# A change to a kernel

A Trainium2 kernel in raw Bass. Each change is traced through the code before it is run; then its result is given, and at the end why.

## The inputs

From the reference program:

~~~python
kernel_name = 'mk_flamingo_gated_d2_seqx_r8_71bb53'
~~~

The reference program's inputs, by name, type and shape:

~~~text
x: float32 [16, 64, 512]
ctx_1024: float32 [16, 64, 128]
_lenS2: int32 [16]
mask_SxS2_ff0: float32 [64, 64]
g_xattn: float32 [2]
g_ffn: float32 [2]
L0_xattn_L_sy: float32 [64, 64]
L0_xattn_L_gy_w: float32 [64, 128]
L0_xattn_L_gy_b: float32 [64]
L0_xattn_L_yy_w: float32 [512, 64]
L0_xattn_L_yy_b: float32 [512]
L0_xattn_L_ys: float32 [256, 512]
L0_xattn_L_ss: float32 [256, 64]
L0_xattn_L_gs_w: float32 [256, 128]
L0_xattn_L_gs_b: float32 [256]
L0_xattn_Wa_s: float32 [64, 64]
L0_xattn_Wa_h: float32 [64, 128]
L0_xattn_ba: float32 [64]
L0_xattn_conv_w: float32 [10, 1, 101]
L0_xattn_Wa_f: float32 [64, 10]
L0_xattn_va: float32 [64]
L0_ffn_gate_w: float32 [16, 512]
L0_ffn_bias: float32 [16]
L0_ffn_Wg: float32 [16, 256, 512]
L0_ffn_Wu: float32 [16, 256, 512]
L0_ffn_Wd: float32 [16, 512, 256]
L0_ffn_Sg: float32 [256, 512]
L0_ffn_Su: float32 [256, 512]
L0_ffn_Sd: float32 [512, 256]
L1_ffn_gate_w: float32 [16, 512]
L1_ffn_w_gate_up: float32 [16, 256, 512]
L1_ffn_w_down: float32 [16, 512, 128]
L1_ffn_shared_w_gate_up: float32 [1024, 512]
L1_ffn_shared_w_down: float32 [512, 512]
~~~

## The kernel

This version passes the check below. Parts that the changes do not touch are left out, as marked.

~~~python
from contextlib import ExitStack
import numpy as np
import concourse.bass as bass
from concourse import mybir
ALU = mybir.AluOpType
ACT = mybir.ActivationFunctionType
AX = mybir.AxisListType
F32 = mybir.dt.float32
F16 = mybir.dt.float16
BF16 = mybir.dt.bfloat16
I32 = mybir.dt.int32
U32 = mybir.dt.uint32
P = 128
B, L, H = 16, 64, 512
T, D, HS = 64, 128, 64
A, FCH, KW = 64, 10, 101
NTOK = B * L
NT = NTOK // P
HC = H // P
PAD = 13
KWP = KW + 2 * PAD
NU = T // 2
UA = 12
CHUNKS = [(0, 6), (6, 12), (12, 22), (22, 32)]
E = 16
G, R, HD = 8, 4, 16
EPS = 1e-5
PSCALE = 1024.0
class Moe:
    def __init__(self, tag, inter, top, shared):
        self.tag, self.I, self.K, self.shared = tag, inter, top, shared
        self.IC = inter // P
        self.NB = NTOK * top // P + E - 1
        assert self.NB % 4 == 3
class Turn:
    def __init__(self, j, c):
        self.j, self.c = j, c
        self.par, self.slot = c % 2, c % 4
        self.n = 4 * j + c
        self.h = 2 * j + c // 2
        self.q = j + c // 4
    def next(self, d=1):
        return Turn(self.j, self.c + d)
MOES = [Moe("f0", 256, 4, 1), Moe("f1", 128, 2, 2)]
NEG = -1e30
# ... lines 46 to 68 left out
def build(nc, a, out, stage):
    _, where = constants()
    with ExitStack() as ctx:
        def sb(name, shape, dt=F32):
            return ctx.enter_context(nc.sbuf_tensor(name, shape, dt))
        def ps(name, shape=(P, 512)):
            return ctx.enter_context(nc.psum_tensor(name, list(shape), F32))
        def sem(name):
            return ctx.enter_context(nc.semaphore(name))
        bank = [ps(f"bank{i}") for i in range(8)]
        const = sb("const", [P, sum(n for _, n in where.values())])
        def cn(name, rows=P):
            at, n = where[name]
            return const[0:rows, at:at + n]
        ident = cn("ident")
# ... lines 84 to 100 left out
        wasT = sb("wasT", [HS, 2, A])
# ... lines 102 to 106 left out
        lgyT = sb("lgyT", [D, HS])
        lsyT = sb("lsyT", [HS, HS])
# ... lines 109 to 114 left out
        toepA = toep_w[:, 0:2048].bitcast(BF16)
        toepB = toep_w[:, 2048:4096].bitcast(BF16)
        ctx3 = sb("ctx3", [P, 3, 8 * D], BF16)
        comb_d = nc.dram_tensor("comb_d", [P + T, A], F32).ap()
        enc = sb("enc", [P, NU * B])
        pre = region[0:HS, 8192:12288].rearrange("p (l g b) -> p l g b", l=L, g=4)
        ghist = sb("ghist", [D, L, B])
        ctxr = ghist[:, :, :].rearrange("p l b -> p (l b)")
        shist = sb("shist", [HS, L + 1, B])
        prebuf = sb("prebuf", [HS, 4, B])
        s2 = sb("s2", [HS, B])
        c2 = sb("c2", [HS, B])
        al2 = sb("al2", [P, 2, B], F16)
        encloc = sb("encloc", [P, NU * B])
        pact = sb("pact", [P, NU * B])
        th = sb("th", [P, NU * B])
# ... lines 131 to 133 left out
        rinv = sb("rinv", [B, 1])
        pn = sb("pn", [P, 2 * T])
        ae = sb("ae", [P, 2, B], F16)
        enc3 = sb("enc3", [P, 3, NU * B], BF16)
        identb = sb("identb", [P, P], BF16)
        gT = sb("gT", [D, B])
        tg = sb("tg", [HS, 4, B])
        la = sb("la", [HS, B])
        lb = sb("lb", [HS, B])
        tc = sb("tc", [HS, B])
        yg = sb("yg", [HS + 1, NTOK])
# ... lines 145 to 155 left out
        NYG = 8
        yrow = [hidT[:, i // 2, (i % 2) * H:(i % 2 + 1) * H] for i in range(NYG)]
        NBM = MOES[0].NB
        KM = MOES[0].K
# ... lines 160 to 194 left out
        hd = [nc.dram_tensor(f"hid_d{m}", [NTOK, H], F32).ap() for m in range(2)]
        yd = [nc.dram_tensor(f"y_d{m}", [mo.NB * P, H], F32).ap() for m, mo in enumerate(MOES)]
# ... lines 197 to 204 left out
        aT = [x[:, :].rearrange("p (c t) -> p c t", c=4) for x in (enc, th)]
        arec = [sb(f"arec{i}", [P, P]) for i in range(2)]
        attT = region[:, 8192:12288].rearrange("p (r t) -> p r t", r=R)
        RO = bank[2]
        def gate(g):
            return RO[0:HS, 0:B] if g == 3 else RG[0:HS, g * B:(g + 1) * B]
        def loc(u0, u1):
            return bank[0][:, u0 * B:u1 * B] if u0 < UA else bank[7][:, (u0 - UA) * B:(u1 - UA) * B]
        SW, EB, AT, GT, RG = bank[1], bank[3], bank[4], bank[5], bank[6]
        names = """x_in w_in dchain achain  rstd_rdy hid_rdy tr_rdy tr_used pre_mm pre_used toep_mm comb_rdy comb_st toep_in toep_hi toep_rest ctx_hi ctx_rest
        enc_mm enc_used w_ready init_rdy loc_rdy th_rdy al_rdy eb_rdy nmax_rdy p_rdy r_rdy at_rdy ae_rdy
        alT_rdy gt_rdy gT_rdy rg_rdy tg_rdy c2_rdy tc_rdy s_rdy prebuf_rdy ghist_rdy shist_rdy pb_free
        yg_mm yg_rdy y_mm x1_rdy out_done stat_rdy
        qkv_rdy as_mm  smx_rdy am_rdy aexp_rdy at_mm aT_rdy ao_mm ao_used attb_mm att_x""".split()
# ... lines 219 to 224 left out
        WLOADS = [(const[:, :], a["const"]), (ctxT[:, :, :], a["ctxT"]), (ctxP[:, :, :], a["ctxP"]), (lens_i[:, :], a["lens"]),
# ... lines 226 to 232 left out
        NW = len(WLOADS) + 3
        @block.sync
        def _(sp):
            for i in range(NT):
                sp.dma_start(xres[:, i, :], a["x"][i * P:(i + 1) * P, :]).then_inc(s["x_in"], 16)
            for dst, src in WLOADS:
                sp.dma_start(dst, src).then_inc(s["w_in"], 16)
            sp.wait_ge(s["init_rdy"], 1)
            sp.dma_start(convp[:, PAD:PAD + KW], a["convw"]).then_inc(s["w_in"], 16)
            sp.dma_start(va2[0:A, 1:2], a["va"]).then_inc(s["w_in"], 16)
# ... lines 243 to 249 left out
            def mixture(m):
                mo = MOES[m]
                q = lambda n: s[f"{mo.tag}_{n}"]
                for h in range(mo.shared):
                    if m == 0:
                        sp.wait_ge(s["yg_mm"], 1)
                    else:
                        sp.wait_ge(s["f0_o_mm"], 4 + MOES[0].NB)
                    sp.dma_start(wbuf1[h][:, :, :], a[f"s1_{m}"][h]).then_inc(q("sw_in"), 16)
                    sp.dma_start(wbuf2[h][:, :, :], a[f"s2_{m}"][h]).then_inc(q("sw_in"), 16)
                for i in range(NT):
                    sp.wait_ge(s["hid_rdy"], (2 * m + 1) * NT + i + 1)
                    sp.dma_start(hd[m][i * P:(i + 1) * P, :], hid[:, i, :]).then_inc(q("hid_st"), 16)
                sp.wait_ge(q("eb_rdy"), 1)
                sp.wait_ge(q("sh_o"), NT * mo.shared)
                def weights(b):
                    sp.wait_ge(q("o_mm"), b.n + 1)
                    e = sp.value_load(ebi[0:1, bass.ds(b.n, 1)], min_val=0, max_val=E - 1)
                    sp.dma_start(wbuf1[b.slot][:, :, 0:2 * mo.I], a[f"w1_{m}"][bass.ds(e, 1)].rearrange("x p c n -> (x p) c n")).then_inc(q(f"w_in{b.slot}"), 16)
                    sp.dma_start(wbuf2[b.slot][:, 0:mo.IC, :], a[f"w2_{m}"][bass.ds(e, 1)].rearrange("x p c n -> (x p) c n")).then_inc(q(f"w_in{b.slot}"), 16)
                def store(b):
                    sp.wait_ge(q("ob_rdy"), b.n + 2)
                    sp.dma_start(yd[m][bass.ds(b.n * P, P), :], ob[b.par][:, :]).then_inc(q(f"ob_st{b.par}"), 16)
                def step(b, more=True):
                    if more:
                        weights(b.next(3))
                    store(b)
                for c_ in range(3):
                    weights(Turn(0, c_))
                step(Turn(0, 0))
                with sp.Fori(0, (mo.NB - 7) // 4) as j:
                    for c_ in range(1, 5):
                        step(Turn(j, c_))
                for n in range(mo.NB - 6, mo.NB):
                    step(Turn(0, n), more=n + 3 < mo.NB)
# ... lines 285 to 291 left out
        def _(v):
            ch = [0]
            def link(ins):
                ch[0] += 1
                ins.then_inc(s["dchain"], 1)
                v.wait_ge(s["dchain"], ch[0])
# ... lines 298 to 303 left out
            link(v.memset(yg[HS:HS + 1, :], 1.0))
            v.memset(prebuf[:, 0, 0:1], 0.0).then_inc(s["init_rdy"], 1)
            v.memset(ae[:, :, :], 0.0).then_inc(s["alT_rdy"], 1)
            v.memset(toepB[0:T, :], 0.0)
            v.memset(prebuf[:, 1, 0:1], 0.0).then_inc(s["s_rdy"], 1)
            def layernorm_stats():
                for i in range(NT):
                    ins = v.bn_stats(stats[:, i, :], xres[:, i, :])
                link(ins)
                for i in range(NT):
                    ins = v.bn_aggr(mv[:, i, :], stats[:, i, :])
                link(ins)
                v.tensor_scalar(vareps[:, :], mv[:, :, 1], EPS, None, ALU.add).then_inc(s["stat_rdy"], 1)
            def layernorm_apply(n):
                v.wait_ge(s["rstd_rdy"], n)
                if n >= 3:
                    v.wait_ge(s["f0_hid_st"], 16 * NT)
                for i in range(NT):
                    src, dst = xres[:, i, :], hid[:, i, :]
                    if n == 3:
                        src = src.rearrange("p (g r d) -> p g r d", g=G, r=R)
                        dst = dst.rearrange("p (r g d) -> p g r d", g=G, r=R)
                    v.tensor_scalar(dst, src, mv[:, i, 0:1], rstd[:, i:i + 1], ALU.subtract,
                                    ALU.mult).then_inc(s["hid_rdy"], 1)
            def transposed(n):
                for i in range(NT):
                    v.wait_ge(s["tr_rdy"], (n - 1) * NT + i + 1)
                    src = bank[i % 2][:, :].rearrange("p (c t) -> p c t", c=HC)
                    if n == 3:
                        dst = hidT[:, :, :].rearrange("p c t -> p (c t)").rearrange(
                            "p (b c l) -> p c l b", b=B, c=HC)[:, :, i * 8:(i + 1) * 8, :]
                        for c in range(HC):
                            ins = v.tensor_copy(dst[:, c], src[:, c].rearrange("p (l b) -> p l b", b=B))
                        ins.then_inc(s["tr_used"], 1)
                    else:
                        v.tensor_copy(hidT[:, :, i * P:(i + 1) * P], src).then_inc(s["tr_used"], 1)
# ... lines 340 to 350 left out
            link(v.memset(nmax[:, :], 0.0))
            v.tensor_scalar(maskb[:, :], cn("tcount", B), lens_f[:, 0:1], NEG, ALU.is_ge, ALU.mult).then_inc(s["w_ready"], 1)
            for n in range(8):
                g, hf = n // 2, n % 2
                v.wait_ge(s["pre_mm"], n + 1)
                v.tensor_scalar(pre[:, hf * 32:(hf + 1) * 32, g, :],
                                bank[n % 2][0:HS, :].rearrange("p (l b) -> p l b", b=B), gsb[:, g:g + 1],
                                2.0 if g == 2 else 1.0, ALU.add, ALU.mult).then_inc(s["pre_used"], 1)
            v.wait_ge(s["enc_mm"], 1)
            v.tensor_scalar(enc[:, :], bank[2][:, :], bacol[:, 0:1], None, ALU.add).then_inc(s["enc_used"], 1)
            v.wait_ge(s["toep_mm"], 1)
            v.tensor_scalar(comb[0:KWP, :], bank[3][0:KWP, 0:A], 1.0 / PSCALE, None, ALU.mult).then_inc(s["comb_rdy"], 1)
            cflat = ctxP[:, :, :].rearrange("p j d -> p (j d)")
            v.tensor_scalar(cflat, cflat, 1.0 / PSCALE, None, ALU.mult).then_inc(s["ctx_rest"], 1)
            v.wait_ge(s["ctx_hi"], 1)
            v.tensor_tensor(ctxr[:, :], cflat, ctx3[:, 0, :], ALU.subtract).then_inc(s["ctx_rest"], 1)
            v.wait_ge(s["ctx_hi"], 2)
            v.tensor_tensor(ctx3[:, 2, :], ctxr[:, :], ctx3[:, 1, :], ALU.subtract).then_inc(s["ctx_rest"], 1)
            v.tensor_copy(identb[:, :], ident)
            link(v.tensor_copy(enc3[:, 0, :], enc[:, :]))
            link(v.tensor_tensor(encloc[:, :], enc[:, :], enc3[:, 0, :], ALU.subtract))
            link(v.tensor_copy(enc3[:, 1, :], encloc[:, :]))
            v.tensor_tensor(enc3[:, 2, :], encloc[:, :], enc3[:, 1, :], ALU.subtract)
            v.wait_ge(s["toep_hi"], 1)
            v.tensor_tensor(tr_f[T:P, :], tr_f[T:P, :], toepA[T:P, :], ALU.subtract).then_inc(s["toep_rest"], 1)
            v.wait_ge(s["toep_hi"], 2)
            v.tensor_tensor(toepB[T:P, :], tr_f[T:P, :], toepA[T:P, :], ALU.subtract).then_inc(s["toep_rest"], 1)
            base = ch[0]
            PER = 2
            with v.Fori(0, L) as l:
                k = [0]
                def clink(ins):
                    k[0] += 1
                    ins.then_inc(s["dchain"], 1)
                    v.wait_ge(s["dchain"], base + l * PER + k[0])
                v.wait_ge(s["eb_rdy"], l + 1)
                v.tensor_reduce(nmax[:, :], EB[0:B, 0:T], AX.X, ALU.max, negate=True).then_inc(s["nmax_rdy"], 1)
                v.wait_ge(s["p_rdy"], l + 1)
                clink(v.reciprocal(rinv[:, :], psum_e[:, :]))
                v.tensor_scalar(pn[0:B, :].rearrange("p (r t) -> p r t", r=2), prob[:, :].unsqueeze(1).broadcast_to([B, 2, T]),
                                rinv[:, 0:1], PSCALE, ALU.mult, ALU.mult).then_inc(s["r_rdy"], 1)
                v.wait_ge(s["at_rdy"], l + 1)
                v.tensor_copy(al2[:, 0, :], AT[:, 0:B]).then_inc(s["al_rdy"], 1)
                halves = [(slice(h * T, (h + 1) * T), slice(h * 8, (h + 1) * 8)) for h in range(2)]
                for r_, b_ in halves:
                    v.tensor_copy(ae[r_, 0, b_], AT[r_, b_])
                v.wait_ge(s["al_rdy"], 2 * l + 1)
                for r_, b_ in halves:
                    ins = v.tensor_tensor(ae[r_, 1, b_], AT[r_, b_], al2[r_, 0, b_], ALU.subtract)
                ins.then_inc(s["ae_rdy"], 1)
                v.tensor_tensor(al2[:, 1, :], AT[:, 0:B], al2[:, 0, :], ALU.subtract).then_inc(s["al_rdy"], 1)
                v.wait_ge(s["gt_rdy"], l + 1)
                v.wait_ge(s["ghist_rdy"], l + 1)
                v.tensor_reduce(gT[:, :], GT[:, 0:2 * B].rearrange("p (s b) -> p b s", s=2), AX.X,
                                ALU.add).then_inc(s["gT_rdy"], 1)
                v.wait_ge(s["tg_rdy"], 2 * l + 1)
                v.scalar_tensor_tensor(la[:, :], tg[:, 0, :], 1.0, tg[:, 2, :], ALU.add, ALU.mult)
                clink(v.scalar_tensor_tensor(lb[:, :], tg[:, 1, :], 1.0, c2[:, :], ALU.add, ALU.mult))
                v.scalar_tensor_tensor(c2[:, :], lb[:, :], 0.5, la[:, :], ALU.mult, ALU.add).then_inc(s["c2_rdy"], 1)
                v.wait_ge(s["tg_rdy"], 2 * l + 2)
                v.wait_ge(s["tc_rdy"], l + 1)
                v.wait_ge(s["shist_rdy"], l + 1)
                v.scalar_tensor_tensor(s2[:, :], tg[:, 3, :], 1.0, tc[:, :], ALU.add, ALU.mult).then_inc(s["s_rdy"], 1)
                assert k[0] == PER
            ch[0] += L * PER
# ... lines 416 to 422 left out
            def route(m):
                mo = MOES[m]
                K, NB, NK = mo.K, mo.NB, NT * mo.K
# ... lines 426 to 432 left out
                else:
# ... lines 434 to 436 left out
                    v.tensor_tensor(sc2[:, :, :], lg, smax[:, :].unsqueeze(2).broadcast_to([P, NT, E]),
                                    ALU.subtract).then_inc(q("exp_in"), 1)
                    v.wait_ge(q("act_done"), 1)
                    link(v.tensor_reduce(wsum[:, :], sc[:, :, :], AX.X, ALU.add))
# ... lines 441 to 476 left out
                link(v.tensor_reduce(ebf[:, 0:NB], ecmp[:, 0:NB, :], AX.X, ALU.add))
                v.tensor_scalar(ebi[:, 0:NB], ebf[:, 0:NB], float(E - 1), None, ALU.min).then_inc(q("eb_rdy"), 1)
                link(v.scalar_tensor_tensor(place[:, :, :], bstart[:, :].unsqueeze(1).broadcast_to([P, NT, E]), float(P),
                                            cum[:, :, :], ALU.mult, ALU.add))
# ... lines 481 to 503 left out
            def shared(m):
                mo = MOES[m]
                q = lambda n: s[f"{mo.tag}_{n}"]
                N = NT * mo.shared
                def inner(n):
                    p_ = n % 2
                    hb = bank[p_]
                    v.wait_ge(q("sh_th"), n + 1)
                    link(v.scalar_tensor_tensor(ga[p_][:, :], gth[p_][:, :], 1.0, hb[:, 0:256], ALU.add, ALU.mult))
                    v.tensor_tensor(zb[p_][:, :], ga[p_][:, :], hb[:, 256:512], ALU.mult).then_inc(q("sh_z"), 1)
                def outer(n):
                    p_ = n % 2
                    v.wait_ge(q("sh_zt"), n + 1)
                    v.tensor_copy(zT[p_][:, :, :], bank[2][:, 0:256].rearrange("p (c t) -> p c t", c=2)).then_inc(q("sh_ztr"), 1)
                    v.wait_ge(q("sh_o"), n + 1)
                    i = n % NT
                    if n >= NT:
                        v.wait_ge(q("sh_x"), n - NT + 1)
                    v.scalar_tensor_tensor(xres[:, i, :], bank[3 + p_][:, :], halfg[:, 2 + m:3 + m], xres[:, i, :],
                                           ALU.mult, ALU.add).then_inc(q("sh_x"), 1)
# ... lines 524 to 528 left out
            def experts(m):
                mo = MOES[m]
                I, IC = mo.I, mo.IC
                q = lambda n: s[f"{mo.tag}_{n}"]
                base = ch[0]
                def inner(b):
                    v.wait_ge(q("th_rdy"), b.n + 1)
                    v.scalar_tensor_tensor(ga[b.par][:, 0:I], gth[b.par][:, 0:I], 1.0, bank[2 + b.par][:, 0:I], ALU.add,
                                           ALU.mult).then_inc(s["dchain"], 1)
                    v.wait_ge(s["dchain"], base + 1 + b.n)
                    v.tensor_tensor(zb[b.par][:, 0:I], ga[b.par][:, 0:I], bank[2 + b.par][:, I:2 * I], ALU.mult).then_inc(q("z_rdy"), 1)
                def outer(b):
                    v.wait_ge(q("zt_mm"), b.n + 1)
                    v.tensor_copy(zT[b.par][:, 0:IC, :], bank[4][:, 0:I].rearrange("p (c t) -> p c t", c=IC)).then_inc(q("zt_rdy"), 1)
                def step(b, first=False):
                    if not first:
                        outer(b.next(-1))
                    inner(b)
# ... lines 547 to 567 left out
            def attention():
                base = ch[0]
                def scores(n, par):
                    v.wait_ge(s["as_mm"], n + 1)
                    v.wait_ge(s["aexp_rdy"], n + 1)
                    sb_ = bank[par][:, :].rearrange("p (g t) -> p g t", g=G)
                    v.tensor_tensor(sm[par][:, :, :], sb_, amask[:, :].unsqueeze(1).broadcast_to([P, G, T]),
                                    ALU.add).then_inc(s["smx_rdy"], 1)
                    v.wait_ge(s["smx_rdy"], n + 1)
                    v.tensor_reduce(amax[par][:, :], sm[par][:, :, :], AX.X, ALU.max).then_inc(s["dchain"], 1)
                    v.wait_ge(s["dchain"], base + 1 + n)
                    v.tensor_tensor(sm[par][:, :, :], sm[par][:, :, :], amax[par][:, :].unsqueeze(2).broadcast_to([P, G, T]),
                                    ALU.subtract).then_inc(s["am_rdy"], 1)
                def norm(n, par, b, rp):
                    v.wait_ge(s["ao_mm"], n + 5)
                    v.reciprocal(arec[par][:, :], bank[4 + par][:, P:2 * P]).then_inc(s["ao_used"], 1)
                    v.wait_ge(s["ao_used"], 2 * n + 5)
                    dst = attT[:, :, :].rearrange("p r (l b) -> p b r l", b=B)[:, bass.ds(b, 1), 2 * rp:2 * rp + 2, :]
                    v.tensor_tensor(dst, bank[4 + par][:, 0:P].rearrange("p (x r l) -> p x r l", x=1, r=2),
                                    arec[par][:, :].rearrange("p (x r l) -> p x r l", x=1, r=2), ALU.mult).then_inc(s["ao_used"], 1)
                def step(n, q_, b, first=False, last=False):
                    if not last:
                        scores(n, q_ % 2)
                    if not first:
                        norm(n - 2, q_ % 2, b - 1, q_ % 2)
                N = 2 * B
# ... lines 594 to 629 left out
        def _(g):
            def rstds(n):
                g.wait_ge(s["stat_rdy"], n)
                g.tensor_tensor(rstd[:, :], vareps[:, :], cn("half")[:, 0:NT], ALU.pow).then_inc(s["rstd_rdy"], 1)
            g.wait_ge(s["w_in"], 16 * NW)
            rstds(1)
            g.wait_ge(s["pre_used"], 8)
            g.wait_ge(s["init_rdy"], 1)
            g.memset(shist[:, 0, :], 0.0).then_inc(s["shist_rdy"], 1)
            g.wait_ge(s["ctx_rest"], 3)
            g.memset(ghist[:, 0, :], 0.0).then_inc(s["ghist_rdy"], 1)
            g.wait_ge(s["pb_free"], 1)
            g.tensor_copy(prebuf[:, :, :], pre[:, 0, :, :]).then_inc(s["prebuf_rdy"], 1)
            def keep(l):
                g.wait_ge(s["gT_rdy"], l + 1)
                g.tensor_copy(ghist[:, l, :], gT[:, :]).then_inc(s["ghist_rdy"], 1)
                g.wait_ge(s["s_rdy"], l + 2)
                g.tensor_copy(shist[:, l + 1, :], s2[:, :]).then_inc(s["shist_rdy"], 1)
            with g.Fori(0, L - 1) as l:
                g.wait_ge(s["pb_free"], l + 2)
                g.tensor_copy(prebuf[:, :, :], pre[:, l + 1, :, :]).then_inc(s["prebuf_rdy"], 1)
                keep(l)
            keep(L - 1)
# ... lines 653 to 671 left out
                def batch(b, par):
                    g.wait_ge(s["ao_mm"], 2 * b + 2)
                    g.tensor_copy(qb[par][:, :], qT[:, bass.ds(b, 1), :].rearrange("p x y -> p (x y)"))
                    g.tensor_tensor(kb[par][:, :, :], ctxT[:, :, bass.ds(b, 1)].rearrange("p t x -> p x t").broadcast_to([P, G, T]),
                                    cn("gmask").unsqueeze(2).broadcast_to([P, G, T]), ALU.mult)
                    g.tensor_tensor(vb[par][:, :], ctxD[:, bass.ds(b, 1), :].rearrange("p x y -> p (x y)"), cn("vmask"),
                                    ALU.mult).then_inc(s["qkv_rdy"], 1)
# ... lines 679 to 688 left out
        def _(c):
            c.preload_act_table(ACT.Tanh)
            c.wait_ge(s["w_in"], 16 * NW)
            c.activation(gates_g[:, :], gates_g[:, :], ACT.Tanh).then_inc(s["achain"], 1)
            c.wait_ge(s["ctx_rest"], 1)
            c.copy(ctx3[:, 0, :], ctxP[:, :, :].rearrange("p j d -> p (j d)")).then_inc(s["ctx_hi"], 1)
            c.wait_ge(s["ctx_rest"], 2)
            c.copy(ctx3[:, 1, :], ctxr[:, :]).then_inc(s["ctx_hi"], 1)
            c.wait_ge(s["toep_in"], 32)
            c.copy(toepA[:, :], tr_f[:, :]).then_inc(s["toep_hi"], 1)
            c.wait_ge(s["toep_rest"], 1)
            c.copy(toepA[T:P, :], tr_f[T:P, :]).then_inc(s["toep_hi"], 1)
            with c.Fori(0, L) as l:
                for n, (u0, u1) in enumerate(CHUNKS):
                    if u0 in (0, UA):
                        c.wait_ge(s["loc_rdy"], 2 * l + 1 + (u0 == UA))
                    c.activation(th[:, u0 * B:u1 * B], loc(u0, u1), ACT.Tanh).then_inc(s["th_rdy"], 1)
                c.wait_ge(s["nmax_rdy"], l + 1)
                c.activation(prob[:, :], EB[0:B, 0:T], ACT.Exp, bias=nmax[:, 0:1],
                             accum_out=psum_e[:, :]).then_inc(s["p_rdy"], 1)
                c.wait_ge(s["rg_rdy"], 2 * l + 1)
                c.activation(tg[:, 0:3, :], RG[0:HS, 0:3 * B].rearrange("p (g b) -> p g b", g=3), ACT.Tanh,
                             scale=0.5).then_inc(s["tg_rdy"], 1)
                c.wait_ge(s["rg_rdy"], 2 * l + 2)
                c.activation(tg[:, 3, :], RO[0:HS, 0:B], ACT.Tanh, scale=0.5).then_inc(s["tg_rdy"], 1)
                c.wait_ge(s["c2_rdy"], l + 1)
                c.activation(tc[:, :], c2[:, :], ACT.Tanh, scale=0.5).then_inc(s["tc_rdy"], 1)
            for n in range(2):
                c.wait_ge(s["yg_mm"], n + 1)
                c.activation(yg[0:HS, n * 512:(n + 1) * 512], bank[2 + n][0:HS, :], ACT.Tanh,
                             bias=gyb[:, 0:1]).then_inc(s["yg_rdy"], 1)
            def mixture(m):
                mo = MOES[m]
                I = mo.I
                q = lambda n: s[f"{mo.tag}_{n}"]
                lg = bank[6][:, 0:NT * E].rearrange("p (i e) -> p i e", e=E)
                if m == 0:
                    c.wait_ge(q("logit_mm"), 1)
                    c.activation(sc[:, :, :], lg, ACT.Tanh, scale=0.5).then_inc(q("act_done"), 1)
                else:
                    c.wait_ge(q("exp_in"), 1)
                    c.activation(sc[:, :, :], sc2[:, :, :], ACT.Exp).then_inc(q("act_done"), 1)
                for n in range(NT * mo.shared):
                    c.wait_ge(q("sh_mm"), n + 1)
                    if n >= 2:
                        c.wait_ge(q("sh_z"), n - 1)
                    c.activation(gth[n % 2][:, :], bank[n % 2][:, 0:256], ACT.Tanh, scale=0.5).then_inc(q("sh_th"), 1)
                def turned(b):
                    c.wait_ge(q("xt_mm"), b.n + 3)
                    c.copy(xgT[b.par][:, :, :], bank[b.par][:, :].rearrange("p (c t) -> p c t", c=HC)).then_inc(q("xt_rdy"), 1)
                def inner(b):
                    c.wait_ge(q("h_mm"), b.n + 1)
                    c.activation(gth[b.par][:, 0:I], bank[2 + b.par][:, 0:I], ACT.Tanh, scale=0.5).then_inc(q("th_rdy"), 1)
                def out_(b):
                    c.wait_ge(q("o_mm"), b.n + 5)
                    c.wait_ge(q(f"ob_st{b.par}"), 16 * (b.h + 1))
                    c.mul(ob[b.par][:, :], bank[5][:, :], 0.5).then_inc(q("ob_rdy"), 1)
                def step(b, first=False, last=False):
                    if not last:
                        turned(b.next())
                    if not first:
                        out_(b.next(-1))
                    inner(b)
                for par in range(2):
                    c.sem_inc(q(f"ob_st{par}"), 16)
                c.sem_inc(q("ob_rdy"), 1)
                turned(Turn(0, 0))
                step(Turn(0, 0), first=True)
                with c.Fori(0, (mo.NB - 3) // 4) as j:
                    for c_ in range(1, 5):
                        step(Turn(j, c_))
                step(Turn(0, mo.NB - 2))
                step(Turn(0, mo.NB - 1), last=True)
                out_(Turn(0, mo.NB - 1))
            def attention():
                def probs(n, par):
                    c.wait_ge(s["am_rdy"], n + 1)
                    c.activation(ap_[par][:, :], sm[par][:, :, :].rearrange("p g t -> p (g t)"), ACT.Exp).then_inc(s["aexp_rdy"], 1)
                def turned(n, par):
                    c.wait_ge(s["at_mm"], n + 1)
                    c.copy(aT[par][:, :, :], bank[2 + par][:, :].rearrange("p (c t) -> p c t", c=4)).then_inc(s["aT_rdy"], 1)
                def step(n, q_, first=False, last=False):
                    if not last:
                        probs(n, q_ % 2)
                    if not first:
                        turned(n - 1, (q_ + 1) % 2)
                N = 2 * B
# ... lines 776 to 787 left out
        def _(t):
            def turn_hidden(n):
                for i in range(NT):
                    t.wait_ge(s["hid_rdy"], (n - 1) * NT + i + 1)
                    if i >= 2:
                        t.wait_ge(s["tr_used"], (n - 1) * NT + i - 1)
                    for c in range(HC):
                        ins = t.transpose(bank[i % 2][:, c * P:(c + 1) * P], hid[:, i, c * P:(c + 1) * P], ident)
                    ins.then_inc(s["tr_rdy"], 1)
            t.wait_ge(s["w_in"], 16 * NW)
            turn_hidden(1)
            t.wait_ge(s["w_ready"], 1)
            t.wait_ge(s["tr_used"], NT)
            for n in range(8):
# ... lines 802 to 808 left out
            for t2 in range(2):
                ins = t.matmul(bank[2][t2 * A:(t2 + 1) * A, :], wahT[:, :], ctxT[:, 1 - t2:T:2, :], start=True, stop=True)
            ins.then_inc(s["enc_mm"], 1)
            t.matmul(bank[3][0:KWP, 0:A], convp[:, :], wafT[:, :], start=True, stop=True).then_inc(s["toep_mm"], 1)
            t.wait_ge(s["pre_used"], 8)
            t.wait_ge(s["enc_used"], 1)
            t.wait_ge(s["comb_rdy"], 1)
            t.wait_ge(s["ctx_rest"], 3)
            t.wait_ge(s["toep_rest"], 2)
            t.transpose(bank[7][0:B, 0:B], ident[0:B, 0:B], ident[0:B, 0:B]).then_inc(s["pb_free"], 1)
            def locations(us, parts=3, first=0):
                for u in us:
                    w = slice((NU - 1 - u) * P, (NU - u) * P)
                    dst = loc(u, u + 1)
                    if first == 0:
                        t.matmul(dst, toepA[:, w], al2[:, 0, :], start=False, stop=False)
                        ins = t.matmul(dst, toepB[:, w], al2[:, 0, :], start=False, stop=False)
                    if parts == 3:
                        ins = t.matmul(dst, toepA[:, w], al2[:, 1, :], start=False, stop=False)
                return ins
            def state(u0, u1):
                t.matmul(loc(u0, u1).rearrange("p (u b) -> p u b", b=B), wasT[:, :, :].rearrange("p r a -> p (r a)"),
                         s2[:, :].unsqueeze(1).broadcast_to([HS, u1 - u0, B]), start=False, stop=True).then_inc(s["loc_rdy"], 1)
            def encoder(u0, u1):
                for k in range(3):
                    t.matmul(loc(u0, u1), identb[:, :], enc3[:, k, u0 * B:u1 * B], start=(k == 0), stop=False)
            U0, U2 = 9, 27
            t.wait_ge(s["alT_rdy"], 1)
            encoder(0, UA)
            encoder(UA, NU)
            locations(range(0, U2))
            with t.Fori(0, L) as l:
                t.wait_ge(s["prebuf_rdy"], l + 1)
                t.wait_ge(s["s_rdy"], l + 1)
                state(0, UA)
                locations(range(U2, NU))
                state(UA, NU)
                t.matmul(EB[0:B, 0:T], ident[0:B, 0:B], maskb[:, :], start=True, stop=False)
                for n, (u0, u1) in enumerate(CHUNKS):
                    t.wait_ge(s["th_rdy"], 4 * l + n + 1)
                    for u in range(u0, u1):
                        ins = t.matmul(EB[0:B, 2 * u:2 * u + 2], th[:, u * B:(u + 1) * B], va2[:, :], start=False, stop=(u == NU - 1))
                ins.then_inc(s["eb_rdy"], 1)
                t.matmul(RG[0:HS, 0:3 * B], ident[0:HS, 0:HS], prebuf[:, 0:3, :].rearrange("p g b -> p (g b)"), start=True, stop=False)
                t.matmul(RO[0:HS, 0:B], ident[0:HS, 0:HS], prebuf[:, 3, :], start=True, stop=False)
                for g in range(4):
                    ins = t.matmul(gate(g), lss[:, g * HS:(g + 1) * HS], s2[:, :], start=False, stop=False)
                ins.then_inc(s["pb_free"], 1)
                encoder(0, UA)
                t.wait_ge(s["r_rdy"], l + 1)
                t.transpose(AT[:, 0:P], pn[:, :], ident).then_inc(s["at_rdy"], 1)
                encoder(UA, NU)
                t.wait_ge(s["al_rdy"], 2 * l + 1)
                locations(range(0, U0), parts=2)
                t.wait_ge(s["ae_rdy"], l + 1)
                for j in range(8):
                    for k in range(3):
                        ins = t.matmul(GT[:, 0:2 * B].rearrange("p (s b) -> p s b", s=2)[:, :, j:B:8],
                                       ctx3[:, k, j * D:(j + 1) * D], ae[:, :, j:B:8], start=(k == 0), stop=(k == 2))
                ins.then_inc(s["gt_rdy"], 1)
                t.wait_ge(s["al_rdy"], 2 * l + 2)
                locations(range(0, U0), first=2)
                locations(range(U0, UA))
                t.wait_ge(s["gT_rdy"], l + 1)
                for g in range(4):
                    ins = t.matmul(gate(g), lgs[:, g * HS:(g + 1) * HS], gT[:, :], start=False, stop=(g >= 2))
                    if g >= 2:
                        ins.then_inc(s["rg_rdy"], 1)
                locations(range(UA, U2))
            t.wait_ge(s["s_rdy"], L + 1)
            for u0, u1 in ((0, UA), (UA, NU)):
                state(u0, u1)
            t.wait_ge(s["ghist_rdy"], L + 1)
            t.wait_ge(s["shist_rdy"], L)
            for n in range(2):
                t.matmul(bank[2 + n][0:HS, :], lgyT[:, :], ghist[:, n * 32:(n + 1) * 32, :], start=True, stop=False)
                t.matmul(bank[2 + n][0:HS, :], lsyT[:, :], shist[:, n * 32:(n + 1) * 32, :], start=False,
                         stop=True).then_inc(s["yg_mm"], 1)
            for i in range(NT):
                t.wait_ge(s["yg_rdy"], i // 4 + 1)
                if i >= 2:
                    t.wait_ge(s["x1_rdy"], i - 1)
                t.matmul(bank[i % 2][:, :], yg[:, i * P:(i + 1) * P], yyT[:, :], start=True, stop=True).then_inc(s["y_mm"], 1)
            def mixture(m):
                mo = MOES[m]
                I, IC, K, NB = mo.I, mo.IC, mo.K, mo.NB
# ... lines 895 to 901 left out
                def sh_in(n):
                    h, i, p_ = n // NT, n % NT, n % 2
                    t.wait_ge(q("sw_in"), 32 * mo.shared)
                    if n >= 2:
                        t.wait_ge(q("sh_z"), n - 1)
                    for c in range(HC):
                        ins = t.matmul(bank[p_][:, :], hidT[:, c, i * P:(i + 1) * P], wbuf1[h][:, c, :], start=(c == 0),
                                       stop=(c == HC - 1))
                    ins.then_inc(q("sh_mm"), 1)
                def sh_turn(n):
                    t.wait_ge(q("sh_z"), n + 1)
                    if n >= 1:
                        t.wait_ge(q("sh_ztr"), n)
                    for c in range(2):
                        ins = t.transpose(bank[2][:, c * P:(c + 1) * P], zb[n % 2][:, c * P:(c + 1) * P], ident)
                    ins.then_inc(q("sh_zt"), 1)
                def sh_out(n):
                    t.wait_ge(q("sh_ztr"), n + 1)
                    if n >= 2:
                        t.wait_ge(q("sh_x"), n - 1)
                    for c in range(2):
                        ins = t.matmul(bank[3 + n % 2][:, :], zT[n % 2][:, c, :], wbuf2[n // NT][:, c, :], start=(c == 0),
                                       stop=(c == 1))
                    ins.then_inc(q("sh_o"), 1)
                t.wait_ge(q("route_oh"), 1)
                rhs = msum[:, :, :].rearrange("p i e -> p (i e)")
                t.matmul(bank[7][:, 0:NT * E], cn("before"), rhs, start=True, stop=True)
                t.matmul(bank[7][:, NT * E:2 * NT * E], cn("ones"), rhs, start=True, stop=True).then_inc(q("pos_mm"), 1)
                for n in range(NT * K):
                    t.wait_ge(q("hot_rdy"), n + 1)
                    t.matmul(bank[6][:, 0:2 * NB], lowhot[n % 4][:, :], highhot[n % 4][:, :, 0:NB], start=(n == 0),
                             stop=(n == NT * K - 1)).then_inc(q("hot_mm"), 1)
                N = NT * mo.shared
# ... lines 935 to 941 left out
                def turn(b):
                    t.wait_ge(q(f"xg_in{b.par}"), 16 * (b.h + 1))
                    for c in range(HC):
                        ins = t.transpose(bank[b.par][:, c * P:(c + 1) * P], xg[b.par][:, c * P:(c + 1) * P], ident)
                    ins.then_inc(q("xt_mm"), 1)
                def inner(b):
                    t.wait_ge(q(f"w_in{b.slot}"), 32 * (b.q + 1))
                    t.wait_ge(q("xt_rdy"), b.n + 1)
                    for c in range(HC):
                        ins = t.matmul(bank[2 + b.par][:, 0:2 * I], xgT[b.par][:, c, :], wbuf1[b.slot][:, c, 0:2 * I], start=(c == 0),
                                       stop=(c == HC - 1))
                    ins.then_inc(q("h_mm"), 1)
                def zturn(b):
                    t.wait_ge(q("z_rdy"), b.n + 1)
                    for c in range(IC):
                        ins = t.transpose(bank[4][:, c * P:(c + 1) * P], zb[b.par][:, c * P:(c + 1) * P], ident)
                    ins.then_inc(q("zt_mm"), 1)
                def outer(b):
                    t.wait_ge(q("zt_rdy"), b.n + 1)
                    t.wait_ge(q("ob_rdy"), b.n + 1)
                    for c in range(IC):
                        ins = t.matmul(bank[5][:, :], zT[b.par][:, c, :], wbuf2[b.slot][:, c, :], start=(c == 0), stop=(c == IC - 1))
                    ins.then_inc(q("o_mm"), 1)
                def step(b, first=False, last=False):
                    if not last:
                        turn(b.next())
                    if not first:
                        zturn(b.next(-1))
                    inner(b)
                    if not first:
                        outer(b.next(-1))
# ... lines 973 to 983 left out
            def attention():
                def scores(n, par, bpar, b, rp):
                    t.wait_ge(s["qkv_rdy"], b + 1)
                    t.matmul(bank[par][:, :], qb[bpar][:, rp * P:(rp + 1) * P], kb[bpar][:, :, :], start=True,
                             stop=True).then_inc(s["as_mm"], 1)
                def turn(n, par):
                    t.wait_ge(s["aexp_rdy"], n + 3)
                    for c in range(4):
                        ins = t.transpose(bank[2 + par][:, c * P:(c + 1) * P], ap_[par][:, c * P:(c + 1) * P], ident)
                    ins.then_inc(s["at_mm"], 1)
                def values(n, par, bpar):
                    t.wait_ge(s["aT_rdy"], n + 1)
                    t.wait_ge(s["ao_used"], 2 * n + 2)
                    for c in range(4):
                        t.matmul(bank[4 + par][32 * c:32 * c + 32, 0:P], vb[bpar][:, 32 * c:32 * c + 32], aT[par][:, c, :],
                                 start=True, stop=True)
                    for c in range(4):
                        ins = t.matmul(bank[4 + par][32 * c:32 * c + 32, P:2 * P], cn("vmask")[:, 0:32], aT[par][:, c, :],
                                       start=True, stop=True)
                    ins.then_inc(s["ao_mm"], 1)
                def step(n, q_, b, bq, scr=True, trn=True, val=True):
                    if scr:
                        scores(n, q_ % 2, bq % 2, b, q_ % 2)
                    if trn:
                        turn(n - 1, (q_ + 1) % 2)
                    if val:
                        values(n - 2, q_ % 2, (bq + 1) % 2)
                N = 2 * B
# ... lines 1012 to 1033 left out
def up_layout(w):
    n, rows, _ = w.shape
    return w.reshape(n, rows, HC, P).transpose(0, 3, 2, 1)
def down_layout(w):
    n, _, inner = w.shape
    return w.reshape(n, H, inner // P, P).transpose(0, 3, 2, 1)
def kernel(**inp):
# ... lines 1041 to 1080 left out
    aps = {k: nc.dram_tensor("in_" + k, list(x.shape), mybir.dt.from_np(x.dtype), kind="ExternalInput").ap()
           for k, x in arrays.items()}
    out = nc.dram_tensor("out_0", [NTOK, H], F32, kind="ExternalOutput").ap()
# ... lines 1084 to 1087 left out
~~~

## The check

Each version is built for the chip and then run in the instruction-level simulator with its race detector on. The run must end, and the outputs must be finite and agree with the reference within bounds. A version can fail by a data race, a semaphore race, a deadlock, NaN or inf, wrong values, a read of memory that it has not written, or a refusal by the build. The simulator fills memory that was never written with NaN and refuses most reads of bytes that still belong to an earlier tile.

## Change 1, to the kernel above

~~~diff
--- before.py
+++ after.py
@@ -20,8 +20,8 @@
 PAD = 13
 KWP = KW + 2 * PAD
 NU = T // 2
-UA = 12
-CHUNKS = [(0, 6), (6, 12), (12, 22), (22, 32)]
+GROUPS = [(0, 12), (12, 18), (18, 32)]
+CHUNKS = [(0, 6), (6, 12), (12, 18), (18, 25), (25, 32)]
 E = 16
 G, R, HD = 8, 4, 16
 EPS = 1e-5
@@ -115,11 +115,11 @@
         toepA = toep_w[:, 0:2048].bitcast(BF16)
         toepB = toep_w[:, 2048:4096].bitcast(BF16)
         ctx3 = sb("ctx3", [P, 3, 8 * D], BF16)
+        ctxr = sb("ctxr", [P, 8 * D])
         comb_d = nc.dram_tensor("comb_d", [P + T, A], F32).ap()
         enc = sb("enc", [P, NU * B])
         pre = region[0:HS, 8192:12288].rearrange("p (l g b) -> p l g b", l=L, g=4)
         ghist = sb("ghist", [D, L, B])
-        ctxr = ghist[:, :, :].rearrange("p l b -> p (l b)")
         shist = sb("shist", [HS, L + 1, B])
         prebuf = sb("prebuf", [HS, 4, B])
         s2 = sb("s2", [HS, B])
@@ -134,8 +134,6 @@
         rinv = sb("rinv", [B, 1])
         pn = sb("pn", [P, 2 * T])
         ae = sb("ae", [P, 2, B], F16)
-        enc3 = sb("enc3", [P, 3, NU * B], BF16)
-        identb = sb("identb", [P, P], BF16)
         gT = sb("gT", [D, B])
         tg = sb("tg", [HS, 4, B])
         la = sb("la", [HS, B])
@@ -205,14 +203,14 @@
         aT = [x[:, :].rearrange("p (c t) -> p c t", c=4) for x in (enc, th)]
         arec = [sb(f"arec{i}", [P, P]) for i in range(2)]
         attT = region[:, 8192:12288].rearrange("p (r t) -> p r t", r=R)
-        RO = bank[2]
+        def loc(u0, u1):
+            n = max(n for n in range(3) if u0 >= GROUPS[n][0])
+            return bank[(0, 1, 7)[n]][:, (u0 - GROUPS[n][0]) * B:(u1 - GROUPS[n][0]) * B]
+        SW, RO, EB, AT, GT, RG = bank[4][:, 256:256 + B], bank[2], bank[3], bank[4], bank[5], bank[6]
         def gate(g):
             return RO[0:HS, 0:B] if g == 3 else RG[0:HS, g * B:(g + 1) * B]
-        def loc(u0, u1):
-            return bank[0][:, u0 * B:u1 * B] if u0 < UA else bank[7][:, (u0 - UA) * B:(u1 - UA) * B]
-        SW, EB, AT, GT, RG = bank[1], bank[3], bank[4], bank[5], bank[6]
         names = """x_in w_in dchain achain  rstd_rdy hid_rdy tr_rdy tr_used pre_mm pre_used toep_mm comb_rdy comb_st toep_in toep_hi toep_rest ctx_hi ctx_rest
-        enc_mm enc_used w_ready init_rdy loc_rdy th_rdy al_rdy eb_rdy nmax_rdy p_rdy r_rdy at_rdy ae_rdy
+        enc_mm enc_used w_ready init_rdy loc_rdy sw_rdy pact_rdy th_rdy al_rdy eb_rdy nmax_rdy p_rdy r_rdy at_rdy ae_rdy
         alT_rdy gt_rdy gT_rdy rg_rdy tg_rdy c2_rdy tc_rdy s_rdy prebuf_rdy ghist_rdy shist_rdy pb_free
         yg_mm yg_rdy y_mm x1_rdy out_done stat_rdy
         qkv_rdy as_mm  smx_rdy am_rdy aexp_rdy at_mm aT_rdy ao_mm ao_used attb_mm att_x""".split()
@@ -304,7 +302,6 @@
             link(v.memset(yg[HS:HS + 1, :], 1.0))
             v.memset(prebuf[:, 0, 0:1], 0.0).then_inc(s["init_rdy"], 1)
             v.memset(ae[:, :, :], 0.0).then_inc(s["alT_rdy"], 1)
-            v.memset(toepB[0:T, :], 0.0)
             v.memset(prebuf[:, 1, 0:1], 0.0).then_inc(s["s_rdy"], 1)
             def layernorm_stats():
                 for i in range(NT):
@@ -366,23 +363,34 @@
             v.tensor_tensor(ctxr[:, :], cflat, ctx3[:, 0, :], ALU.subtract).then_inc(s["ctx_rest"], 1)
             v.wait_ge(s["ctx_hi"], 2)
             v.tensor_tensor(ctx3[:, 2, :], ctxr[:, :], ctx3[:, 1, :], ALU.subtract).then_inc(s["ctx_rest"], 1)
-            v.tensor_copy(identb[:, :], ident)
-            link(v.tensor_copy(enc3[:, 0, :], enc[:, :]))
-            link(v.tensor_tensor(encloc[:, :], enc[:, :], enc3[:, 0, :], ALU.subtract))
-            link(v.tensor_copy(enc3[:, 1, :], encloc[:, :]))
-            v.tensor_tensor(enc3[:, 2, :], encloc[:, :], enc3[:, 1, :], ALU.subtract)
             v.wait_ge(s["toep_hi"], 1)
             v.tensor_tensor(tr_f[T:P, :], tr_f[T:P, :], toepA[T:P, :], ALU.subtract).then_inc(s["toep_rest"], 1)
             v.wait_ge(s["toep_hi"], 2)
             v.tensor_tensor(toepB[T:P, :], tr_f[T:P, :], toepA[T:P, :], ALU.subtract).then_inc(s["toep_rest"], 1)
+            def encoder_location(n):
+                u0, u1 = GROUPS[n]
+                return v.tensor_tensor(encloc[:, u0 * B:u1 * B], enc[:, u0 * B:u1 * B], loc(u0, u1), ALU.add)
+            v.wait_ge(s["loc_rdy"], 2)
+            link(encoder_location(0))
+            link(encoder_location(1))
             base = ch[0]
-            PER = 2
+            UB = GROUPS[2][0]
+            PER = 5
             with v.Fori(0, L) as l:
                 k = [0]
                 def clink(ins):
                     k[0] += 1
                     ins.then_inc(s["dchain"], 1)
                     v.wait_ge(s["dchain"], base + l * PER + k[0])
+                v.wait_ge(s["sw_rdy"], l + 1)
+                for n, (u0, u1) in enumerate(CHUNKS):
+                    if u0 == UB:
+                        v.wait_ge(s["loc_rdy"], 3 * l + 3)
+                        clink(encoder_location(2))
+                    sl = slice(u0 * B, u1 * B)
+                    v.tensor_tensor(pact[:, sl].rearrange("p (u b) -> p u b", b=B),
+                                    encloc[:, sl].rearrange("p (u b) -> p u b", b=B),
+                                    SW.unsqueeze(1).broadcast_to([P, u1 - u0, B]), ALU.add).then_inc(s["pact_rdy"], 1)
                 v.wait_ge(s["eb_rdy"], l + 1)
                 v.tensor_reduce(nmax[:, :], EB[0:B, 0:T], AX.X, ALU.max, negate=True).then_inc(s["nmax_rdy"], 1)
                 v.wait_ge(s["p_rdy"], l + 1)
@@ -403,10 +411,14 @@
                 v.wait_ge(s["ghist_rdy"], l + 1)
                 v.tensor_reduce(gT[:, :], GT[:, 0:2 * B].rearrange("p (s b) -> p b s", s=2), AX.X,
                                 ALU.add).then_inc(s["gT_rdy"], 1)
+                v.wait_ge(s["loc_rdy"], 3 * l + 4)
+                clink(encoder_location(0))
                 v.wait_ge(s["tg_rdy"], 2 * l + 1)
                 v.scalar_tensor_tensor(la[:, :], tg[:, 0, :], 1.0, tg[:, 2, :], ALU.add, ALU.mult)
                 clink(v.scalar_tensor_tensor(lb[:, :], tg[:, 1, :], 1.0, c2[:, :], ALU.add, ALU.mult))
                 v.scalar_tensor_tensor(c2[:, :], lb[:, :], 0.5, la[:, :], ALU.mult, ALU.add).then_inc(s["c2_rdy"], 1)
+                v.wait_ge(s["loc_rdy"], 3 * l + 5)
+                clink(encoder_location(1))
                 v.wait_ge(s["tg_rdy"], 2 * l + 2)
                 v.wait_ge(s["tc_rdy"], l + 1)
                 v.wait_ge(s["shist_rdy"], l + 1)
@@ -636,7 +648,6 @@
             g.wait_ge(s["pre_used"], 8)
             g.wait_ge(s["init_rdy"], 1)
             g.memset(shist[:, 0, :], 0.0).then_inc(s["shist_rdy"], 1)
-            g.wait_ge(s["ctx_rest"], 3)
             g.memset(ghist[:, 0, :], 0.0).then_inc(s["ghist_rdy"], 1)
             g.wait_ge(s["pb_free"], 1)
             g.tensor_copy(prebuf[:, :, :], pre[:, 0, :, :]).then_inc(s["prebuf_rdy"], 1)
@@ -700,9 +711,8 @@
             c.copy(toepA[T:P, :], tr_f[T:P, :]).then_inc(s["toep_hi"], 1)
             with c.Fori(0, L) as l:
                 for n, (u0, u1) in enumerate(CHUNKS):
-                    if u0 in (0, UA):
-                        c.wait_ge(s["loc_rdy"], 2 * l + 1 + (u0 == UA))
-                    c.activation(th[:, u0 * B:u1 * B], loc(u0, u1), ACT.Tanh).then_inc(s["th_rdy"], 1)
+                    c.wait_ge(s["pact_rdy"], 5 * l + n + 1)
+                    c.activation(th[:, u0 * B:u1 * B], pact[:, u0 * B:u1 * B], ACT.Tanh).then_inc(s["th_rdy"], 1)
                 c.wait_ge(s["nmax_rdy"], l + 1)
                 c.activation(prob[:, :], EB[0:B, 0:T], ACT.Exp, bias=nmax[:, 0:1],
                              accum_out=psum_e[:, :]).then_inc(s["p_rdy"], 1)
@@ -710,7 +720,7 @@
                 c.activation(tg[:, 0:3, :], RG[0:HS, 0:3 * B].rearrange("p (g b) -> p g b", g=3), ACT.Tanh,
                              scale=0.5).then_inc(s["tg_rdy"], 1)
                 c.wait_ge(s["rg_rdy"], 2 * l + 2)
-                c.activation(tg[:, 3, :], RO[0:HS, 0:B], ACT.Tanh, scale=0.5).then_inc(s["tg_rdy"], 1)
+                c.activation(tg[:, 3, :], gate(3), ACT.Tanh, scale=0.5).then_inc(s["tg_rdy"], 1)
                 c.wait_ge(s["c2_rdy"], l + 1)
                 c.activation(tc[:, :], c2[:, :], ACT.Tanh, scale=0.5).then_inc(s["tc_rdy"], 1)
             for n in range(2):
@@ -816,48 +826,42 @@
             t.wait_ge(s["ctx_rest"], 3)
             t.wait_ge(s["toep_rest"], 2)
             t.transpose(bank[7][0:B, 0:B], ident[0:B, 0:B], ident[0:B, 0:B]).then_inc(s["pb_free"], 1)
+            FIRST = [u0 for u0, _ in GROUPS]
             def locations(us, parts=3, first=0):
                 for u in us:
                     w = slice((NU - 1 - u) * P, (NU - u) * P)
                     dst = loc(u, u + 1)
                     if first == 0:
-                        t.matmul(dst, toepA[:, w], al2[:, 0, :], start=False, stop=False)
-                        ins = t.matmul(dst, toepB[:, w], al2[:, 0, :], start=False, stop=False)
+                        t.matmul(dst, toepA[:, w], al2[:, 0, :], start=(u in FIRST), stop=False)
+                        ins = t.matmul(dst, toepB[T:P, w], al2[T:P, 0, :], start=False, stop=False)
                     if parts == 3:
-                        ins = t.matmul(dst, toepA[:, w], al2[:, 1, :], start=False, stop=False)
+                        ins = t.matmul(dst, toepA[:, w], al2[:, 1, :], start=False, stop=(u + 1 in FIRST or u == NU - 1))
                 return ins
-            def state(u0, u1):
-                t.matmul(loc(u0, u1).rearrange("p (u b) -> p u b", b=B), wasT[:, :, :].rearrange("p r a -> p (r a)"),
-                         s2[:, :].unsqueeze(1).broadcast_to([HS, u1 - u0, B]), start=False, stop=True).then_inc(s["loc_rdy"], 1)
-            def encoder(u0, u1):
-                for k in range(3):
-                    t.matmul(loc(u0, u1), identb[:, :], enc3[:, k, u0 * B:u1 * B], start=(k == 0), stop=False)
             U0, U2 = 9, 27
+            (_, UA), (_, UB), _ = GROUPS
             t.wait_ge(s["alT_rdy"], 1)
-            encoder(0, UA)
-            encoder(UA, NU)
-            locations(range(0, U2))
+            locations(range(0, UA)).then_inc(s["loc_rdy"], 1)
+            locations(range(UA, UB)).then_inc(s["loc_rdy"], 1)
+            locations(range(UB, U2))
             with t.Fori(0, L) as l:
                 t.wait_ge(s["prebuf_rdy"], l + 1)
                 t.wait_ge(s["s_rdy"], l + 1)
-                state(0, UA)
-                locations(range(U2, NU))
-                state(UA, NU)
+                t.matmul(SW, wasT[:, :, :].rearrange("p r a -> p (r a)"), s2[:, :], start=True,
+                         stop=True).then_inc(s["sw_rdy"], 1)
+                locations(range(U2, NU)).then_inc(s["loc_rdy"], 1)
                 t.matmul(EB[0:B, 0:T], ident[0:B, 0:B], maskb[:, :], start=True, stop=False)
                 for n, (u0, u1) in enumerate(CHUNKS):
-                    t.wait_ge(s["th_rdy"], 4 * l + n + 1)
+                    t.wait_ge(s["th_rdy"], 5 * l + n + 1)
                     for u in range(u0, u1):
                         ins = t.matmul(EB[0:B, 2 * u:2 * u + 2], th[:, u * B:(u + 1) * B], va2[:, :], start=False, stop=(u == NU - 1))
                 ins.then_inc(s["eb_rdy"], 1)
                 t.matmul(RG[0:HS, 0:3 * B], ident[0:HS, 0:HS], prebuf[:, 0:3, :].rearrange("p g b -> p (g b)"), start=True, stop=False)
-                t.matmul(RO[0:HS, 0:B], ident[0:HS, 0:HS], prebuf[:, 3, :], start=True, stop=False)
+                t.matmul(gate(3), ident[0:HS, 0:HS], prebuf[:, 3, :], start=True, stop=False)
                 for g in range(4):
                     ins = t.matmul(gate(g), lss[:, g * HS:(g + 1) * HS], s2[:, :], start=False, stop=False)
                 ins.then_inc(s["pb_free"], 1)
-                encoder(0, UA)
                 t.wait_ge(s["r_rdy"], l + 1)
                 t.transpose(AT[:, 0:P], pn[:, :], ident).then_inc(s["at_rdy"], 1)
-                encoder(UA, NU)
                 t.wait_ge(s["al_rdy"], 2 * l + 1)
                 locations(range(0, U0), parts=2)
                 t.wait_ge(s["ae_rdy"], l + 1)
@@ -868,18 +872,17 @@
                 ins.then_inc(s["gt_rdy"], 1)
                 t.wait_ge(s["al_rdy"], 2 * l + 2)
                 locations(range(0, U0), first=2)
-                locations(range(U0, UA))
+                locations(range(U0, UA)).then_inc(s["loc_rdy"], 1)
                 t.wait_ge(s["gT_rdy"], l + 1)
                 for g in range(4):
                     ins = t.matmul(gate(g), lgs[:, g * HS:(g + 1) * HS], gT[:, :], start=False, stop=(g >= 2))
                     if g >= 2:
                         ins.then_inc(s["rg_rdy"], 1)
-                locations(range(UA, U2))
-            t.wait_ge(s["s_rdy"], L + 1)
-            for u0, u1 in ((0, UA), (UA, NU)):
-                state(u0, u1)
+                locations(range(UA, UB)).then_inc(s["loc_rdy"], 1)
+                locations(range(UB, U2))
+            locations(range(U2, NU))
             t.wait_ge(s["ghist_rdy"], L + 1)
-            t.wait_ge(s["shist_rdy"], L)
+            t.wait_ge(s["shist_rdy"], L + 1)
             for n in range(2):
                 t.matmul(bank[2 + n][0:HS, :], lgyT[:, :], ghist[:, n * 32:(n + 1) * 32, :], start=True, stop=False)
                 t.matmul(bank[2 + n][0:HS, :], lsyT[:, :], shist[:, n * 32:(n + 1) * 32, :], start=False,
~~~

### Trace

1. Diff, in order:
   - `UA` becomes `GROUPS` (0-12, 12-18, 18-32), and `CHUNKS` goes from four to five.
   - `ctxr` gets its own [128, 1024] fp32 buffer in place of the `ghist` alias; `enc3` and `identb` go.
   - `loc` maps groups to banks 0, 1, 7. `SW` moves to columns 256-271 of bank 4.
   - Semaphores `sw_rdy` and `pact_rdy` are new.
   - The memset of `toepB[0:T]` goes.
   - Vector forms `encloc` = enc + location and `pact` = encloc + SW. `PER` goes from 2 to 5.
   - GpSimd loses its `ctx_rest` wait.
   - Scalar reads `pact` instead of PSUM.
   - TensorE loses `state` and `encoder`, gains start flags, new `loc_rdy` increments and the `SW` matmul.
   - After the loop `s_rdy` is no longer awaited, and `shist_rdy` is awaited at L + 1.

2. `ctxr` and the removed GpSimd wait. That wait kept `ghist[:, 0, :]` from being cleared over live `ctxr`. `ctxr = sb("ctxr", [P, 8 * D])` is now separate memory, so the memset meets nothing. TensorE still waits `ctx_rest` 3 for `ctx3`. Growth is 4096 − 3072 − 256 = 768 bytes per partition. Several allocations are left out, so no total can be formed.

3. `loc_rdy` by hand. Before the loop TensorE adds 1 after units 0-11 and 1 after 12-17, giving 2; Vector waits 2.
   - Trip l adds group 2 (3l+3), group 0 (3l+4) and group 1 (3l+5).
   - Trip 0: 3, 4, 5. Trip 30: 93, 94, 95. Trip 63: 192, 193, 194.
   - Vector waits `3 * l + 3`, `+ 4`, `+ 5` for groups 2, 0, 1. All increments come from one queue whose matmuls complete in order, so each value has one meaning.

4. The chain on `dchain`. Links per trip are group 2, the reciprocal, group 0, `lb` and group 1: five, so `assert k[0] == PER` holds. Only chunk (18, 25) satisfies `u0 == UB`, so group 2 links once. `base` is taken after the two added `link` calls, and `ch[0] += L * PER` still follows.

5. Does Vector see `enc` written? It wrote `enc` with `enc_used`. TensorE waits `enc_used` 1 before `pb_free` and the first locations, and Vector waits `loc_rdy` 2 before reading. `encloc` is not read before its links: groups 0 and 1 are linked in the previous trip or the prologue, and group 2 just before its chunk.

6. Start and accumulate bits.
   - `start=(u in FIRST)` hits u = 0, 12, 18, the first write of each bank per round. For bank 0 the `parts=2` pass issues u = 0 with start; `first=2` then adds only the second half for units 0-8, and units 9-11 find clear bits and overwrite.
   - For bank 7, 18-26 come at the end of trip l and 27-31 in trip l+1. Does anything start in bank 7 between? `SW` starts bank 4, `EB` bank 3; nothing else touches 7.
   - Bank 7's earlier transpose is wiped by the start at u = 18. The Trainium skill says a first matmul clears the bits of the whole bank in its quadrants, which is what this layout needs.
   - Stop falls at u = 11, 17 and 31, each group's last matmul.

7. Are PSUM banks read while rewritten?
   - Bank 0: Vector's read at 3l+4 is linked; TensorE rewrites only after `al_rdy` 2(l+1)+1, later on Vector.
   - Bank 1: read at 3l+5, linked; rewritten after `gT_rdy` l+2.
   - Bank 7: read at 3l+3, linked; rewritten after `gT_rdy` l+1 in the same trip.
   - During the reads TensorE is on other banks: 2, 6, 1, 7 after group 0's signal, 7 and 4 after group 1's, 3, 6 and 2 after group 2's.

8. Bank 4 holds both `SW` and `AT`. Could the `SW` matmul of trip l+1 meet Vector's last `AT` read? That read carries `al_rdy` 2l+2, which TensorE has waited for. Could the `AT` transpose meet an `SW` read? TensorE waits every `th_rdy` up to 5l+5, Scalar incremented those after `pact_rdy`, and `pact_rdy` is attached to the instruction that reads `SW`. Closed both ways; overwriting `SW`'s bits harms nothing since each product is a single matmul.

9. `pact` and `th` reuse. Scalar waits `5 * l + n + 1`, with five increments per trip (trip 63: 316 to 320). Vector rewrites `pact` in trip l+1 after it passed `eb_rdy` l+1, which follows all Tanh reads. Scalar rewrites `th` after the new `pact_rdy`, itself behind `eb_rdy`.

10. `toepB[0:T]` is now unwritten. The matmul uses `toepB[T:P, w]` with `al2[T:P, 0, :]`: both operands start at partition 64, a legal row start, contraction 64. The dropped half contributed zero. It shares rows 64-127 with the preceding 128-row matmul, so it is not a disjoint row tile writing concurrently. No printed line reads the lower half.

11. `al2` is rewritten after `at_rdy` l+1. The transpose follows 27-31 of this trip on TensorE, and matmuls finish in program order, so every old reader is done.

12. Operands. Each new add has one PSUM input and an SBUF output; the `encoder_location` widths are 192, 96, 224 columns, inside a bank. `SW` is [128, 16] from a 64-row contraction. `gate(3)` names the same `RO` columns as before. `UA` and `UB` are assigned inside the functions that use them.

13. Possible deadlock: Vector blocks at `loc_rdy` 3l+4 after signalling `gT_rdy`; TensorE's increment precedes its own wait for `gT_rdy`. Then 3l+5 needs only `gT_rdy`. Scalar's `tc` needs `c2_rdy`, issued before the 3l+5 wait. `sw_rdy` needs only `s_rdy` and `prebuf_rdy`. No cycle appears.

14. Loop exit. Without the `s_rdy` wait, what protects banks 2 and 3 for `yg_mm`? `shist_rdy` L + 1 = 65 is 1 memset plus 64 copies, the last after `s_rdy` 65, which follows Vector's `tg_rdy` wait for Scalar's read of bank 2, the reads of `EB`, and the linked reads of banks 0 and 1. The extra `locations(range(U2, NU))` finishes bank 7's group and has no reader.

15. The arithmetic keeps encoder, location and state terms, now added in fp32, so values should stay close. The riskiest new access is `SW` sharing bank 4 with `AT`; `t.wait_ge(s["al_rdy"], 2 * l + 2)` and the `th_rdy` waits close it. The residue is the 768 bytes that cannot be summed. The forecast is a pass.

Verdict before the run: it passes the check (chance of passing: 88 in 100).

### Result

The version passed the check.

## Why change 1 passed

A near version failed with a data race:

~~~text
PsumBankConflict: PSUM bank conflict (core 0): PE WRITE(bank1) and the earlier DVE READ(bank1) both use PSUM bank 1, partitions 0-31, and nothing orders them: the earlier instruction is DVE instruction #1476 and engine PE is only synchronized with DVE instructions through #1475.
Prior Instruction I-938 : DVE TensorTensor wait:S[loc_rdy]>=R[DVE_tmp_935] out=[dt.float32@encloc_set+192:[[512, 128], [1, 96]]] in=[dt.float32@enc_set+192:[[512, 128], [1, 96]], dt.float32@bank1_set:[[512, 128], [1, 96]]] op=AluOpType.add  update:S[dchain]++1
[cut]
~~~

From that version to this one:

~~~diff
--- before.py
+++ after.py
@@ -726,5 +726,5 @@
             for n in range(2):
                 c.wait_ge(s["yg_mm"], n + 1)
-                c.activation(yg[0:HS, n * 512:(n + 1) * 512], bank[3 + n][0:HS, :], ACT.Tanh,
+                c.activation(yg[0:HS, n * 512:(n + 1) * 512], bank[2 + n][0:HS, :], ACT.Tanh,
                              bias=gyb[:, 0:1]).then_inc(s["yg_rdy"], 1)
             def mixture(m):
@@ -883,8 +883,8 @@
             locations(range(U2, NU))
             t.wait_ge(s["ghist_rdy"], L + 1)
-            t.wait_ge(s["shist_rdy"], L)
+            t.wait_ge(s["shist_rdy"], L + 1)
             for n in range(2):
-                t.matmul(bank[3 + n][0:HS, :], lgyT[:, :], ghist[:, n * 32:(n + 1) * 32, :], start=True, stop=False)
-                t.matmul(bank[3 + n][0:HS, :], lsyT[:, :], shist[:, n * 32:(n + 1) * 32, :], start=False,
+                t.matmul(bank[2 + n][0:HS, :], lgyT[:, :], ghist[:, n * 32:(n + 1) * 32, :], start=True, stop=False)
+                t.matmul(bank[2 + n][0:HS, :], lsyT[:, :], shist[:, n * 32:(n + 1) * 32, :], start=False,
                          stop=True).then_inc(s["yg_mm"], 1)
             for i in range(NT):
~~~

The easiest place to break is the exit of the recurrence. The output matmuls reuse bank 1: `t.matmul(bank[i % 2][:, :], yg[:, i * P:(i + 1) * P]` at i = 1. Vector reads bank 1 in `clink(encoder_location(1))` as late as trip 63, after `c2_rdy`. The change deletes `t.wait_ge(s["s_rdy"], L + 1)`, so one wait carries this order: `t.wait_ge(s["shist_rdy"], L + 1)`. Value 65 is one memset plus 64 copies. The last copy waits for `s_rdy` 65, which Vector raises after the linked bank 1 read.

The near version waited for only 64. That needs the copy of l = 62, hence `s_rdy` 64, raised in trip 62. The other path, `yg_rdy`, runs through Scalar's last `tc` and `c2_rdy`, which Vector issues before the bank 1 read. The message fits: the 96-column add that reads bank 1 and writes `encloc` at offset 192 (group 1) is DVE #1476, and PE is synchronized only through #1475, likely the `c2` instruction. The PE writer's own line is not printed; likely it is the y matmul at i = 1. The near version's banks 3 and 4 for `yg` differ too, but the blamed bank is 1. The rule comes from the message, and the Trainium skill agrees: engines must be ordered per bank and quadrant.

The trace in hindsight. The forecast was right. Step 14 decided it: it counted `shist_rdy` 65 as one memset plus 64 copies, took it back through `s_rdy` 65 and included the linked reads of banks 0 and 1. Step 7's reuse of bank 1 "after `gT_rdy` l+2" covers the trips that have a successor; the last trip's reuse rests on step 14. Step 15 ranked `SW` in bank 4 as riskiest, while the near version broke on bank 1 at the exit. The unsummed 768 bytes of step 2 are settled: the version built and ran. Step 10's 64-row matmul between 128-row ones is settled for the simulator; on a chip it is not run.

To carry over. When a change moves PSUM reads to another engine and drops a wait at a loop's exit, trace the last trip's read of each bank to the first write after the loop, and count whether the remaining wait names the last increment or the one before it.
